# A change to a kernel

A Trainium2 kernel in raw Bass. Each change is traced through the code before it is run; then its result is given, and at the end why.

## The inputs

From the reference program:

~~~python
kernel_name = 'mk_rec_standalone_d1_rec_r8_3a41ec'
~~~

The reference program's inputs, by name, type and shape:

~~~text
r_x: float32 [512, 32, 128]
r_noise: float32 [512, 32, 8]
L0_rec_ln1_w: float32 [128]
L0_rec_ln1_b: float32 [128]
L0_rec_ln2_w: float32 [128]
L0_rec_ln2_b: float32 [128]
L0_rec_Wq: float32 [4, 128, 32]
L0_rec_Wk: float32 [4, 128, 32]
L0_rec_Wv: float32 [4, 128, 32]
L0_rec_Wo: float32 [128, 128]
L0_rec_bo: float32 [128]
L0_rec_Wr: float32 [128, 8]
L0_rec_br: float32 [8]
L0_rec_Wn: float32 [128, 8]
L0_rec_bn: float32 [8]
L0_rec_Wsk: float32 [128, 1]
L0_rec_bsk: float32 [1]
L0_rec_W1: float32 [8, 128, 512]
L0_rec_b1: float32 [8, 512]
L0_rec_W2: float32 [8, 512, 128]
L0_rec_b2: float32 [8, 128]
~~~

## The kernel

This version passes the check below. Parts that the changes do not touch are left out, as marked.

~~~python
from contextlib import ExitStack
import concourse.bass as bass
from concourse import mybir
ALU = mybir.AluOpType
ACT = mybir.ActivationFunctionType
AX = mybir.AxisListType
F32 = mybir.dt.float32
F32R = mybir.dt.float32r
BF16 = mybir.dt.bfloat16
U32 = mybir.dt.uint32
P = 128
EPS = 1e-5
NEG = -1e30
def wait(eng, sem, value):
    if not (isinstance(value, int) and value <= 0):
        eng.wait_ge(sem, value)
def build(nc, x, noise, ln1_w, ln1_b, ln2_w, ln2_b, Wq, Wk, Wv, Wo, bo, Wr, br, Wn, bn, Wsk, bsk,
          W1, b1, W2, b2, out):
    B, T, C = x.shape
    H, _, HS = Wq.shape
    E, _, HF = W1.shape
    K = 2
    N = B * T
    J = 4
    G = J * P
    NG = N // G
    NB = P // T
    CH = HF // P
    MG = K * N // G + E
    ER = N + G
    RW = 132
    LW = 96
    NL = 2 * E + 1
    FAR = 1 << 24
    BLANKS = 5
    SCALE = float(C) ** -0.5
# ... lines 37 to 40 left out
    rows = nc.dram_tensor("expert_rows", [E * ER + BLANKS * G, RW], F32, kind="Internal").ap()
    results = nc.dram_tensor("expert_results", [K * N, C], F32, kind="Internal").ap()
    results_t = results.rearrange("(n p k) c -> p n k c", k=K, p=P)
    wsplit1 = nc.dram_tensor("split_weights1", [E * P, 2 * HF + CH], F32, kind="Internal").ap()
    wsplit2 = nc.dram_tensor("split_weights2", [E * P, 2 * HF + 1], F32, kind="Internal").ap()
    ctx = ExitStack()
    with ctx:
        def sb(name, shape, dt=F32):
            return ctx.enter_context(nc.sbuf_tensor(name, shape, dt))
        def sem(name):
            return ctx.enter_context(nc.semaphore(name))
        ident = sb("ident", [P, P])
        before = sb("before", [P, P], BF16)
        ones = sb("ones", [P, P], BF16)
# ... lines 55 to 69 left out
        norm1 = sb("norm1", [C, 2])
        norm2 = sb("norm2", [C, 2])
        one = sb("one", [P, 1])
        xres = sb("xres", [P, N // P, C])
        noise_sb = sb("noise_sb", [P, N // P, E])
        gates = sb("gates", [P, N // P, K])
        keep = sb("keep", [P, N // P])
        gdiff = sb("gdiff", [P, N // P])
        gexp = sb("gexp", [P, N // P])
        gden = sb("gden", [P, N // P])
        gfirst = sb("gfirst", [P, N // P])
        gsecond = sb("gsecond", [P, N // P])
        fill = sb("fill", [P, E + 1])
        stats = sb("stats", [P, 2, J, 6])
        moments = sb("moments", [P, 2, J, 2])
        var_eps = sb("var_eps", [P, 2, J])
        log_var = sb("log_var", [P, 2, J])
        rstd0 = sb("rstd0", [P, 2, J])
        newt_a = sb("newt_a", [P, 2, J])
        newt_b = sb("newt_b", [P, 2, J])
        rstd = sb("rstd", [P, 2, J])
        shift = sb("shift", [P, 2, J])
# ... lines 92 to 109 left out
        spl = sb("spl", [P, J, E])
        nsp = sb("nsp", [P, J, E])
        noisy = sb("noisy", [P, J, E])
        top = sb("top", [P, J, 8])
        top_i = sb("top_i", [P, J, 8], U32)
        top_f = sb("top_f", [P, K, J])
        hot = sb("hot", [P, K, J, E + 1])
        hot_any = sb("hot_any", [P, J, E + 1], BF16)
        rowno = sb("rowno", [P, J, E + 1])
        rowhot = sb("rowhot", [P, K, J, E + 1])
        rows_of = sb("rows_of", [P, 2, K * J], U32)
        token = sb("token", [P, K, J])
# ... lines 122 to 139 left out
        fill_u = sb("fill_u", [P, E], U32)
        region_no = sb("region_no", [P, E])
        count = sb("count", [P, E])
# ... lines 143 to 163 left out
        ps = ctx.enter_context(nc.psum_tensor("ps", [P, 8, 512], F32))
        s_x_in0 = sem("x_in0")
        s_x_in1 = sem("x_in1")
        s_qkv_in = sem("qkv_in")
        s_consts_in = sem("consts_in")
# ... lines 169 to 178 left out
        s_noise_in = sem("noise_in")
# ... lines 180 to 194 left out
        s_norm = sem("norm")
        s_norm_log = sem("norm_log")
        s_norm_r0 = sem("norm_r0")
        s_z1 = sem("z1_made")
        s_z2 = sem("z2_made")
        s_z1T_made = sem("z1T_made")
        s_hT_made = sem("hT_made")
# ... lines 202 to 222 left out
        s_route = sem("route")
        s_noise_abs = sem("noise_abs")
        s_noise_exp = sem("noise_exp")
        s_noise_log = sem("noise_log")
        s_rank_made = sem("rank_made")
        s_token_next = sem("token_next")
        s_pay_made = sem("pay_made")
        s_word_made = sem("word_made")
        s_sent0 = sem("sent0")
        s_sent1 = sem("sent1")
        s_table = sem("table")
        s_fill_u = sem("fill_u")
        s_gate_exp = sem("gate_exp")
        s_gate = sem("gate")
        s_pads_out = sem("pads_out")
        s_zeros_set = sem("zeros_set")
        s_results_zeroed = sem("results_zeroed")
# ... lines 240 to 283 left out
        res_out = [s_res_out0, s_res_out1, s_res_out2, s_res_out3]
        f_in, f_out = [s_f_in0, s_f_in1, s_f_in2, s_f_in3], [s_f_out0, s_f_out1, s_f_out2, s_f_out3]
        Y_BANKS = (4, 7)
        NORM = 7
        ROUTE = 14
        E1 = E + 1
        BIAS = 6
        SENT = 16 * K * J
        QKV = 16 * 5
        CONSTS = 16 * 6
        TABLE = 16
        pay_u = pay[:].bitcast(U32)
        blank_u = blank[:].bitcast(U32)
        def pair(n, par, per):
            if isinstance(n, int):
                return (n // 2) * per
            return n * (per // 2) - par * (per // 2)
        def quad(n, slot, per):
            if isinstance(n, int):
                return (n // 4) * per
            return n * (per // 4) - slot * (per // 4)
        def blocks(eng, body):
            eng.wait_ge(s_table, TABLE)
            used = eng.value_load(blocks_more[0:1, 0:1], min_val=0, max_val=MG - 4) + 4
            for i in range(4):
                body(i, i)
            with eng.Fori(4, MG - 3, 4) as i:
                with eng.If(i < used):
                    for d in range(4):
                        body(i + d, d)
            return used
        def tiles(a, n):
            return a[:, bass.ds(n * J, J), :]
        def tile(a, n, j):
            return a[:, bass.ds(n * J + j, 1), :]
        def pipeline(eng, step):
            for t in range(-2, 5):
                step(t, t % 2)
            with eng.Fori(5, NG - 4, 2) as t:
                step(t, 1)
                step(t + 1, 0)
            for t in range(NG - 3, NG + 3):
                step(t, t % 2)
        def apart(eng, *waits):
            known = [(q, v if isinstance(v, int) else eng.to_reg(v)) for q, v in waits]
            if not all(isinstance(v, int) for _, v in known):
                eng.wait_ge(s_pool_consts, 1)
            for q, v in known:
                wait(eng, q, v)
        def live(n):
            return not isinstance(n, int) or 0 <= n < NG
        def splits(t):
            return (2 * (t + 2), 2 * (t + 2) + 1) if isinstance(t, int) and t < 2 else ()
        def has(i):
            return not isinstance(i, int) or i >= 0
        def upto(n):
            return min(n, NG) if isinstance(n, int) else n
# ... lines 341 to 343 left out
            def load_x(n, par):
                apart(sp, (s_z1, n - 1))
                sp.dma_start(tiles(xres, n), xt[:, bass.ds(n * J, J), :]).then_inc(x_in[par], 16)
            def zero_results(n):
                sp.dma_start(results[bass.ds(n * K * G, K * G), :].rearrange("(p r) c -> p r c", p=P),
                             zeros[:].unsqueeze(1).to_broadcast([P, K * J, C])).then_inc(s_results_zeroed, 16)
            def load_raw(e):
                slot = e % 4
                wait(sp, s_cut_low, e - 3)
                sp.dma_start(raws[slot][:, 0:HF], W1[e]).then_inc(raw_in[slot], 16)
                sp.dma_start(raws[slot][:, HF:2 * HF].rearrange("p (k c) -> p k c", c=C),
                             W2[e].rearrange("(k p) c -> p k c", p=P)).then_inc(raw_in[slot], 16)
            def store_cut(e):
                sp.wait_ge(s_cut_low, e + 1)
                for w, split in enumerate((wsplit1, wsplit2)):
                    sp.dma_start(split[e * P:(e + 1) * P, 0:2 * HF], wcut[e % 4][:, w].bitcast(F32)
                                 ).then_inc(cut_out[e % 4], 16)
# ... lines 361 to 428 left out
            def load_block(i, slot):
                row = sp.value_load(rows_at[0:1, bass.ds(i, 1)], min_val=0, max_val=E * ER + (BLANKS - 1) * G)
                at = sp.value_load(weights_at[0:1, bass.ds(i, 1)], min_val=0, max_val=(E - 1) * P)
                apart(sp, (s_x32_made, i - 3),
                          (s_words_kept, i - 3))
                sp.dma_start(xg[slot], rows[bass.ds(row, G), :].rearrange("(p j) c -> p j c", j=J)
                             ).then_inc(e_in[slot], 16)
                apart(sp, (s_yT_made, i - 3))
                sp.dma_start(w1x[:, slot].bitcast(F32), wsplit1[bass.ds(at, P), :]).then_inc(w1_in[slot], 16)
                sp.dma_start(w2x[:, slot].bitcast(F32), wsplit2[bass.ds(at, P), :]).then_inc(w2_in[slot], 16)
# ... lines 439 to 441 left out
            def load_results(n, slot):
                apart(sp, (s_f_made, n - 3))
                sp.dma_start(yin[slot], results_t[:, bass.ds(n * J, J), :, :]).then_inc(f_in[slot], 16)
# ... lines 445 to 450 left out
        def _(pe):
            def transposes(to, of, ready):
                for j in range(J):
                    m = nc.tensor.transpose(to[:, j * P:(j + 1) * P], of[:, j], ident[:])
                m.then_inc(ready, 1)
            def step(t, par):
# ... lines 457 to 503 left out
                    m.then_inc(s_o_made, 1)
                n = t - 3
                if live(n):
                    pe.wait_ge(s_route, n * ROUTE + 10)
                    wait(pe, s_route, n * ROUTE)
                    for j in range(J):
                        rank = ps[:, 7, 384 + j * E1:384 + (j + 1) * E1]
                        nc.tensor.matmul(rank, before[:], hot_any[:, j, :], start=True, stop=(j == 0))
                        for i in range(j):
                            nc.tensor.matmul(rank, ones[:], hot_any[:, i, :], start=False, stop=(i == j - 1))
                    for j in range(J):
                        m = nc.tensor.matmul(ps[:, 7, 384 + J * E1:384 + (J + 1) * E1], ones[:], hot_any[:, j, :],
                                             start=(j == 0), stop=(j == J - 1))
# ... lines 517 to 543 left out
                n = t - 2
                if live(n):
                    pe.wait_ge(s_nT_made, n + 1)
                    wait(pe, s_route, n * ROUTE - 2)
                    nc.tensor.matmul(ps[:, 7, 0:J * LW].rearrange("p (j l) -> p j l", j=J), ones[:],
                                     bias3[:, 0:LW].unsqueeze(1).to_broadcast([P, J, LW]),
                                     start=True, stop=False)
# ... lines 551 to 556 left out
            def rows_in(i, slot):
                pe.wait_ge(e_in[slot], quad(i, slot, 16) + 16)
                wait(pe, s_x32_made, i)
                transposes(ps[:, 5, :], xg[slot][:, :, 0:C], s_xgT_made)
            def rows_out(i):
                wait(pe, s_yT_made, i + 1)
                wait(pe, s_yrow_copied, i)
                transposes(ps[:, 6, :], yT[:].rearrange("c (j p) -> c j p", j=J), s_yrow_made)
            def first_layer(i, slot, c):
                par = slot % 2
                w_hi = w1x[:, slot, c * P:(c + 1) * P]
                w_lo = w1x[:, slot, HF + c * P:HF + (c + 1) * P]
                if c == 0:
                    pe.wait_ge(s_x_lo, i + 1)
                    pe.wait_ge(w1_in[slot], quad(i, slot, 16) + 16)
                wait(pe, s_h_hi, (i - 1) * CH + c + 1)
                nc.tensor.matmul(ps[:, c, :], w_hi, xhi[:, par], start=True, stop=False)
                nc.tensor.matmul(ps[:, c, :], w_hi, xlo[:, par], start=False, stop=False)
                nc.tensor.matmul(ps[:, c, :], w_lo, xhi[:, par], start=False, stop=True).then_inc(s_h_made, 1)
            def second_layer(i, slot, c):
                w_hi = w2x[:, slot, c * P:(c + 1) * P]
                w_lo = w2x[:, slot, HF + c * P:HF + (c + 1) * P]
                if c == 0:
                    pe.wait_ge(w2_in[slot], quad(i, slot, 16) + 16)
                    wait(pe, s_yT_made, i - 1)
                pe.wait_ge(s_h_lo, i * CH + c + 1)
                bank = Y_BANKS[slot % 2]
                nc.tensor.matmul(ps[:, bank, :], w_hi, hhi[:, c], start=(c == 0), stop=False)
                nc.tensor.matmul(ps[:, bank, :], w_lo, hhi[:, c], start=False, stop=False)
                nc.tensor.matmul(ps[:, bank, :], w_hi, hlo[:, c], start=False, stop=(c == CH - 1)).then_inc(s_y_part, 1)
            def experts(i, slot):
                for c in range(CH):
                    if has(i - 1):
                        second_layer(i - 1, (slot - 1) % 4, c)
                    first_layer(i, slot, c)
                    if c == 0 and has(i - 2):
                        rows_out(i - 2)
                    if c == 1:
                        rows_in(i + 1, (slot + 1) % 4)
# ... lines 596 to 606 left out
        def _(act):
            def norm_rows(z, which, n):
                for j in range(J):
                    m = nc.scalar.activation(z[:, j:j + 1], tile(xres, n, j), ACT.Identity,
                                             bias=shift[:, which, j:j + 1], scale=rstd[:, which, j:j + 1])
                return m
            def step(t, par):
                odd = 1 - par
                n = t - 3
                if live(n):
                    act.wait_ge(s_logits_made, n + 1)
                    logit = ps[:, 7, 0:J * LW].rearrange("p (j l) -> p j l", j=J)
                    nc.scalar.activation(nabs[:], logit[:, :, E:2 * E], ACT.Abs).then_inc(s_noise_abs, 1)
                    act.wait_ge(s_noise_abs, n + 1)
                    nc.scalar.activation(nexp[:], nabs[:], ACT.Exp, scale=-1.0).then_inc(s_noise_exp, 1)
                    act.wait_ge(s_noise_exp, n + 1)
                    nc.scalar.activation(nlog[:], nexp[:], ACT.Ln, bias=one[:]).then_inc(s_noise_log, 1)
                n = t + 1
                if live(n):
                    act.wait_ge(s_z1T_made, n + 1)
                    wait(act, s_v_made, n)
                    if isinstance(n, int) and n == 0:
                        act.wait_ge(s_qkv_in, QKV)
                    nc.scalar.activation(hT[:], ps[:, 4, :], ACT.Identity, bias=norm1[:, 1:2],
                                         scale=norm1[:, 0:1]).then_inc(s_hT_made, 1)
                which = slice(0 if live(t + 2) else 1, 2 if live(t - 2) else 1)
                if live(t + 2) or live(t - 2):
                    act.wait_ge(s_norm, (t + 2) * NORM + 3)
                    nc.scalar.activation(log_var[:, which], var_eps[:, which], ACT.Ln).then_inc(s_norm_log, 1)
                    act.wait_ge(s_norm_log, t + 3)
                    nc.scalar.activation(rstd0[:, which], log_var[:, which], ACT.Exp, scale=-0.5).then_inc(s_norm_r0, 1)
                n = t + 2
                if live(n):
                    act.wait_ge(s_norm, (t + 3) * NORM)
                    wait(act, s_z1T_made, n - 1)
                    norm_rows(z1[:, par], 0, n).then_inc(s_z1, 1)
# ... lines 643 to 668 left out
                if live(n):
                    act.wait_ge(s_z2T_made, n + 1)
                    wait(act, s_logits_made, n)
                    if isinstance(n, int) and n == 0:
                        act.wait_ge(s_consts_in, CONSTS)
                    nc.scalar.activation(nT[:], ps[:, 6, :], ACT.Identity, bias=norm2[:, 1:2],
                                         scale=norm2[:, 0:1]).then_inc(s_nT_made, 1)
                n = t + 1
                if live(n):
# ... lines 678 to 682 left out
                if live(n):
                    wait(act, sent[par], pair(n, par, SENT))
                    if isinstance(n, int) and n == 0:
                        act.wait_ge(s_pay_zeroed, 1)
                    nc.scalar.activation(pay[:, par, :, :, 0:C], z2[:, par].unsqueeze(1).to_broadcast([P, K, J, C]),
                                         ACT.Copy).then_inc(s_pay_made, 1)
                for e in splits(t):
                    slot = e % 4
                    act.wait_ge(raw_in[slot], 32 * (e // 4 + 1))
                    wait(act, cut_out[slot], 32 * (e // 4))
# ... lines 693 to 695 left out
            act.wait_ge(s_pool_consts, 1)
            pipeline(nc.scalar, step)
            act.wait_ge(s_route, NG * ROUTE)
            nc.scalar.activation(gexp[:], gdiff[:], ACT.Exp).then_inc(s_gate_exp, 1)
            def affine_rows(i):
                act.wait_ge(s_xgT_made, i + 1)
                wait(act, s_x_lo, i)
                nc.scalar.activation(x32[:], ps[:, 5, :], ACT.Identity, bias=norm2[:, 1:2],
                                     scale=norm2[:, 0:1]).then_inc(s_x32_made, 1)
            def experts(i, slot):
                for c in range(CH):
                    act.wait_ge(s_h_made, i * CH + c + 1)
                    wait(act, s_h_lo, i * CH + c - 1)
                    b1_c = w1x[:, slot, 2 * HF + c:2 * HF + c + 1].bitcast(F32)
                    nc.scalar.activation(h32[:, c % 2], ps[:, c, :], ACT.Relu, bias=b1_c).then_inc(s_h32_made, 1)
                    wait(act, s_y_part, (i - 1) * CH + c + 1)
                    nc.scalar.activation(hhi[:, c], ps[:, c, :], ACT.Relu, bias=b1_c).then_inc(s_h_hi, 1)
                    if c == 1:
                        affine_rows(i + 1)
            affine_rows(0)
            blocks(nc.scalar, experts)
            def store(n, slot):
                act.wait_ge(s_f_made, n + 1)
                act.dma_start(out_t[:, bass.ds(n * J, J), :], fin[slot]).then_inc(f_out[slot], 16)
# ... lines 720 to 724 left out
        @block.vector
        def _(dve):
            ev = nc.vector
            def make_masks():
                dve.wait_ge(s_pool_consts, 1)
                ev.tensor_reduce(causal[:], in_batch[:].rearrange("p b u -> p u b"), AX.X, ALU.add).then_inc(s_causal_made, 1)
                dve.wait_ge(s_causal_made, 1)
                ev.tensor_copy(mask16[:], causal[:].unsqueeze(1).to_broadcast([P, J, T])).then_inc(s_mask16, 1)
                ev.tensor_copy(ident16[:], ident[:]).then_inc(s_mask16, 1)
            def cut_biases():
                dve.wait_ge(s_biases_in, 16 * 4)
                ev.tensor_copy(bias_h[:], bias_f[:]).then_inc(s_bias_cut, 1)
                dve.wait_ge(s_bias_cut, 1)
                ev.tensor_copy(bias3[0:1], bias_h[0:1]).then_inc(s_bias_cut, 1)
                ev.tensor_tensor(bias_r[:], bias_f[:], bias_h[:], ALU.subtract).then_inc(s_bias_cut, 1)
                dve.wait_ge(s_bias_cut, 3)
                ev.tensor_copy(bias_h[:], bias_r[:]).then_inc(s_bias_cut, 1)
                dve.wait_ge(s_bias_cut, 4)
                ev.tensor_copy(bias3[32:33], bias_h[32:33]).then_inc(s_bias_cut, 1)
                ev.tensor_tensor(bias3[64:65], bias_r[64:65], bias_h[64:65], ALU.subtract).then_inc(s_bias_cut, 1)
            def step(t, par):
# ... lines 746 to 754 left out
                if norms:
# ... lines 756 to 766 left out
                    for w, n in norms:
                        for j in range(J):
                            m = ev.bn_aggr(moments[:, w, j], stats[:, w, j])
                    m.then_inc(s_norm, 1)
                if norms:
                    dve.wait_ge(s_norm, base + 2)
                    ev.tensor_scalar(var_eps[:, which], moments[:, which, :, 1], EPS, None, ALU.add).then_inc(s_norm, 1)
                if isinstance(t, int) and t == -2:
                    make_masks()
                if isinstance(t, int) and t == -1:
                    cut_biases()
                n = t - 3
                if live(n):
                    logit = ps[:, 7, 0:J * LW].rearrange("p (j l) -> p j l", j=J)
                    dve.wait_ge(s_noise_log, n + 1)
                    ev.tensor_scalar(keep[:, bass.ds(n * J, J)], logit[:, :, 2 * E], 0.0, None,
                                     ALU.is_le).then_inc(s_route, 1)
                    if isinstance(n, int) and n == 0:
                        dve.wait_ge(s_noise_in, 16)
                    ev.scalar_tensor_tensor(spl[:], logit[:, :, E:2 * E], 0.0, nlog[:], ALU.max,
                                            ALU.add).then_inc(s_route, 1)
                    dve.wait_ge(s_route, n * ROUTE + 2)
                    ev.tensor_tensor(nsp[:], spl[:], tiles(noise_sb, n), ALU.mult).then_inc(s_route, 1)
                    dve.wait_ge(s_route, n * ROUTE + 3)
                    ev.tensor_tensor(noisy[:], nsp[:], logit[:, :, 0:E], ALU.add).then_inc(s_route, 1)
                if norms:
                    dve.wait_ge(s_norm_r0, t + 3)
                    ev.tensor_tensor(newt_a[:, which], rstd0[:, which], rstd0[:, which], ALU.mult).then_inc(s_norm, 1)
                    dve.wait_ge(s_norm, base + 4)
                    ev.scalar_tensor_tensor(newt_b[:, which], newt_a[:, which], -0.5, var_eps[:, which], ALU.mult,
                                            ALU.mult).then_inc(s_norm, 1)
                    dve.wait_ge(s_norm, base + 5)
                    ev.scalar_tensor_tensor(rstd[:, which], newt_b[:, which], 1.5, rstd0[:, which], ALU.add,
                                            ALU.mult).then_inc(s_norm, 1)
                    dve.wait_ge(s_norm, base + 6)
                    ev.scalar_tensor_tensor(shift[:, which], moments[:, which, :, 0], -1.0, rstd[:, which], ALU.mult,
                                            ALU.mult).then_inc(s_norm, 1)
                n = t
                if live(n):
# ... lines 806 to 810 left out
                    ev.tensor_tensor(sc_m[:], sc, smax[:].unsqueeze(3).to_broadcast([P, H, J, T]),
                                     ALU.subtract).then_inc(s_s_less, 1)
                n = t - 3
                if live(n):
                    apart(dve, (s_route, n * ROUTE + 4))
                    for j in range(J):
                        m = ev.max(top[:, j], noisy[:, j])
                    m.then_inc(s_route, 1)
                    apart(dve, (s_route, n * ROUTE + 5))
                    for j in range(J):
                        m = ev.max_index(top_i[:, j], top[:, j], noisy[:, j])
                    m.then_inc(s_route, 1)
                    ev.tensor_tensor(gdiff[:, bass.ds(n * J, J)], top[:, :, 1], top[:, :, 0],
                                     ALU.subtract).then_inc(s_route, 1)
                    dve.wait_ge(s_route, n * ROUTE + 6)
                    ev.scalar_tensor_tensor(top_f[:], top_i[:, :, 0:K].rearrange("p j k -> p k j"), 1.0,
                                            keep[:, bass.ds(n * J, J)].unsqueeze(1).to_broadcast([P, K, J]),
                                            ALU.add, ALU.mult).then_inc(s_route, 1)
                    dve.wait_ge(s_route, n * ROUTE + 8)
                    ev.tensor_tensor(hot[:].rearrange("p k j e -> p (k j) e"),
                                     top_f[:].rearrange("p k j -> p (k j)").unsqueeze(2).to_broadcast([P, K * J, E1]),
                                     expert_no[:].unsqueeze(1).to_broadcast([P, K * J, E1]),
                                     ALU.is_equal).then_inc(s_route, 1)
                    dve.wait_ge(s_route, n * ROUTE + 9)
                    wait(dve, s_rank_made, n)
                    ev.tensor_tensor(hot_any[:], hot[:, 0], hot[:, 1], ALU.add).then_inc(s_route, 1)
                n = t
                if live(n):
                    dve.wait_ge(s_exp_made, n + 1)
                    ev.tensor_reduce(psum_row[:], probs[:], AX.X, ALU.add).then_inc(s_p_sum, 1)
                n = t - 3
                if live(n):
                    dve.wait_ge(s_rank_made, n + 1)
                    ev.tensor_tensor(rowno[:], ps[:, 7, 384:384 + J * E1].rearrange("p (j e) -> p j e", e=E1),
                                     fill[:].unsqueeze(1).to_broadcast([P, J, E1]), ALU.add).then_inc(s_route, 1)
                n = t
                if live(n):
                    dve.wait_ge(s_p_sum, n + 1)
                    ev.reciprocal(prec[:], psum_row[:]).then_inc(s_p_inv, 1)
                n = t - 3
                if live(n):
                    dve.wait_ge(s_route, n * ROUTE + 11)
                    ev.tensor_tensor(fill[:], fill[:], ps[:, 7, 384 + J * E1:384 + (J + 1) * E1],
                                     ALU.add).then_inc(s_route, 1)
                    ev.tensor_tensor(rowhot[:], hot[:], rowno[:].unsqueeze(1).to_broadcast([P, K, J, E1]),
                                     ALU.mult).then_inc(s_route, 1)
                n = t
                if live(n):
                    dve.wait_ge(s_p_inv, n + 1)
                    ev.tensor_tensor(pn[:], probs[:], prec[:].unsqueeze(3).to_broadcast([P, H, J, T]),
                                     ALU.mult).then_inc(s_p_norm, 1)
                n = t - 3
                if live(n):
                    dve.wait_ge(s_route, n * ROUTE + 13)
                    wait(dve, sent[odd], pair(n, odd, SENT))
                    with nc.allow_low_precision(reason="whole numbers below 2**24 + 1"):
                        ev.tensor_reduce(rows_of[:, odd].rearrange("p (k j) -> p k j", k=K), rowhot[:], AX.X,
# ... lines 868 to 873 left out
                                 pn[:].rearrange("p h j t -> p (h j t)")).then_inc(s_pT_made, 1)
            pipeline(nc.vector, step)
            dve.wait_ge(s_route, NG * ROUTE)
            ev.tensor_copy(fill_u[:], fill[:, 1:E1]).then_inc(s_fill_u, 1)
            ev.tensor_tensor(count[:], fill[:, 1:E1], region_no[:], ALU.subtract).then_inc(s_table, 1)
            dve.wait_ge(s_table, 1)
            ev.tensor_tensor(over[:], count[:].unsqueeze(2).to_broadcast([P, E, NG]),
                             steps512[:].unsqueeze(1).to_broadcast([P, E, NG]), ALU.is_gt).then_inc(s_table, 1)
            dve.wait_ge(s_table, 2)
            ev.tensor_reduce(blocks_of[:], over[:], AX.X, ALU.add).then_inc(s_table, 1)
# ... lines 884 to 907 left out
            ev.tensor_scalar(fours_sum[:], fours_sum[:], 1.0, 4.0, ALU.max, ALU.mult).then_inc(s_table, 1)
            dve.wait_ge(s_table, 15)
            ev.tensor_scalar(blocks_more[:], fours_sum[:], -4.0, None, ALU.add).then_inc(s_table, 1)
            dve.wait_ge(s_gate_exp, 1)
            ev.tensor_scalar(gden[:], gexp[:], 1.0, None, ALU.add).then_inc(s_gate, 1)
            dve.wait_ge(s_gate, 1)
            ev.reciprocal(gfirst[:], gden[:]).then_inc(s_gate, 1)
            dve.wait_ge(s_gate, 2)
            ev.tensor_tensor(gates[:, :, 0], gfirst[:], keep[:], ALU.mult).then_inc(s_gate, 1)
            ev.tensor_tensor(gsecond[:], gexp[:], gfirst[:], ALU.mult).then_inc(s_gate, 1)
            dve.wait_ge(s_gate, 4)
            ev.tensor_tensor(gates[:, :, 1], gsecond[:], keep[:], ALU.mult).then_inc(s_gate, 1)
            dve.wait_ge(s_gate, 5)
            def split_rows(i, par):
                dve.wait_ge(s_x32_made, i + 1)
                wait(dve, s_h_made, (i - 1) * CH)
                ev.tensor_copy(xhi[:, par], x32[:]).then_inc(s_x_hi, 1)
                dve.wait_ge(s_x_hi, i + 1)
                ev.tensor_tensor(xlo[:, par], x32[:], xhi[:, par].bitcast(F32), ALU.subtract).then_inc(s_x_lo, 1)
            def copy_yT(i, slot):
                dve.wait_ge(s_y_part, (i + 1) * CH)
                wait(dve, s_yrow_made, i)
                ev.tensor_scalar(yT[:], ps[:, Y_BANKS[slot % 2], :], w2x[:, slot, 2 * HF:2 * HF + 1].bitcast(F32), None,
                                 ALU.add).then_inc(s_yT_made, 1)
            def copy_rows(i, slot):
                dve.wait_ge(s_yrow_made, i + 1)
                wait(dve, res_out[slot], quad(i, slot, 16 * J))
                ev.tensor_copy(yrow[slot].rearrange("p j c -> p (j c)"), ps[:, 6, :]).then_inc(s_yrow_copied, 1)
            def keep_words(i, slot):
                dve.wait_ge(e_in[slot], quad(i, slot, 16) + 16)
                wait(dve, res_out[slot], quad(i, slot, 16 * J))
                ev.tensor_copy(words[:, slot], xg[slot][:, :, C].bitcast(U32)).then_inc(s_words_kept, 1)
# ... lines 940 to 977 left out
        def _(pool):
# ... lines 979 to 985 left out
            g.memset(below[:], 1.0).then_inc(s_mask_set, 1)
            g.memset(ones[:], 1.0)
            g.memset(one[:], 1.0)
            g.memset(zeros[:], 0.0).then_inc(s_zeros_set, 1)
            g.iota(expert_no[:], [[1, E1]], base=0, channel_multiplier=0, allow_small_or_imprecise_dtypes=True)
            g.iota(fill[:, 1:E1], [[ER, E]], base=0, channel_multiplier=0, allow_small_or_imprecise_dtypes=True)
            g.memset(fill[:, 0:1], float(FAR))
            g.iota(region_no[:], [[ER, E]], base=0, channel_multiplier=0, allow_small_or_imprecise_dtypes=True)
            g.iota(steps512[:], [[G, NG]], base=0, channel_multiplier=0, allow_small_or_imprecise_dtypes=True)
            g.iota(fours[:], [[4, MG // 4]], base=0, channel_multiplier=0, allow_small_or_imprecise_dtypes=True)
# ... lines 996 to 1039 left out
            def scatter(i, slot):
                apart(pool, (s_yrow_copied, i + 1))
                for j in range(J):
                    g.indirect_dma_start(results, bass.IndirectOffsetOnAxis(
                        ap=words[:, slot, j:j + 1], axis=0),
                        yrow[slot][:, j, :], None, bounds_check=K * N - 1,
                        oob_is_err=False).then_inc(res_out[slot], 16)
            def experts(i, slot):
                if has(i - 2):
                    scatter(i - 2, (slot - 2) % 4)
# ... lines 1050 to 1053 left out
_INS = ['r_x', 'r_noise', 'L0_rec_ln1_w', 'L0_rec_ln1_b', 'L0_rec_ln2_w', 'L0_rec_ln2_b', 'L0_rec_Wq', 'L0_rec_Wk',
        'L0_rec_Wv', 'L0_rec_Wo', 'L0_rec_bo', 'L0_rec_Wr', 'L0_rec_br', 'L0_rec_Wn', 'L0_rec_bn', 'L0_rec_Wsk',
        'L0_rec_bsk', 'L0_rec_W1', 'L0_rec_b1', 'L0_rec_W2', 'L0_rec_b2']
def kernel(**inputs):
# ... lines 1058 to 1063 left out
    for name in _INS:
        a = _np.ascontiguousarray(inputs[name])
        arrays[f"in_{name}"] = a
        args.append(nc.dram_tensor(f"in_{name}", a.shape, _mybir.dt.from_np(a.dtype), kind="ExternalInput").ap())
    out = nc.dram_tensor("out_0", inputs['r_x'].shape, _mybir.dt.float32, kind="ExternalOutput").ap()
# ... lines 1069 to 1072 left out
~~~

## The check

Each version is built for the chip and then run in the instruction-level simulator with its race detector on. The run must end, and the outputs must be finite and agree with the reference within bounds. A version can fail by a data race, a semaphore race, a deadlock, NaN or inf, wrong values, a read of memory that it has not written, or a refusal by the build. The simulator fills memory that was never written with NaN and refuses most reads of bytes that still belong to an earlier tile.

## Change 1, to the kernel above

~~~diff
--- before.py
+++ after.py
@@ -73,19 +73,16 @@
         xres = sb("xres", [P, N // P, C])
         noise_sb = sb("noise_sb", [P, N // P, E])
         gates = sb("gates", [P, N // P, K])
-        keep = sb("keep", [P, N // P])
         gdiff = sb("gdiff", [P, N // P])
         gexp = sb("gexp", [P, N // P])
         gden = sb("gden", [P, N // P])
-        gfirst = sb("gfirst", [P, N // P])
-        gsecond = sb("gsecond", [P, N // P])
         fill = sb("fill", [P, E + 1])
         stats = sb("stats", [P, 2, J, 6])
         moments = sb("moments", [P, 2, J, 2])
-        var_eps = sb("var_eps", [P, 2, J])
+        eps = sb("eps", [P, 1])
         log_var = sb("log_var", [P, 2, J])
         rstd0 = sb("rstd0", [P, 2, J])
-        newt_a = sb("newt_a", [P, 2, J])
+        half_sq = sb("half_sq", [P, 2, J])
         newt_b = sb("newt_b", [P, 2, J])
         rstd = sb("rstd", [P, 2, J])
         shift = sb("shift", [P, 2, J])
@@ -111,11 +108,13 @@
         nsp = sb("nsp", [P, J, E])
         noisy = sb("noisy", [P, J, E])
         top = sb("top", [P, J, 8])
+        top2 = sb("top2", [P, N // P, K])
+        skip_sign = sb("skip_sign", [P, J])
+        ones_row = sb("ones_row", [1, P])
         top_i = sb("top_i", [P, J, 8], U32)
         top_f = sb("top_f", [P, K, J])
         hot = sb("hot", [P, K, J, E + 1])
         hot_any = sb("hot_any", [P, J, E + 1], BF16)
-        rowno = sb("rowno", [P, J, E + 1])
         rowhot = sb("rowhot", [P, K, J, E + 1])
         rows_of = sb("rows_of", [P, 2, K * J], U32)
         token = sb("token", [P, K, J])
@@ -195,6 +194,8 @@
         s_norm = sem("norm")
         s_norm_log = sem("norm_log")
         s_norm_r0 = sem("norm_r0")
+        s_norm_sq = sem("norm_sq")
+        s_norm_signs = sem("norm_signs")
         s_z1 = sem("z1_made")
         s_z2 = sem("z2_made")
         s_z1T_made = sem("z1T_made")
@@ -224,6 +225,8 @@
         s_noise_abs = sem("noise_abs")
         s_noise_exp = sem("noise_exp")
         s_noise_log = sem("noise_log")
+        s_skip_sign = sem("skip_sign")
+        s_top_kept = sem("top_kept")
         s_rank_made = sem("rank_made")
         s_token_next = sem("token_next")
         s_pay_made = sem("pay_made")
@@ -233,6 +236,7 @@
         s_table = sem("table")
         s_fill_u = sem("fill_u")
         s_gate_exp = sem("gate_exp")
+        s_gate_diff = sem("gate_diff")
         s_gate = sem("gate")
         s_pads_out = sem("pads_out")
         s_zeros_set = sem("zeros_set")
@@ -284,8 +288,9 @@
         res_out = [s_res_out0, s_res_out1, s_res_out2, s_res_out3]
         f_in, f_out = [s_f_in0, s_f_in1, s_f_in2, s_f_in3], [s_f_out0, s_f_out1, s_f_out2, s_f_out3]
         Y_BANKS = (4, 7)
-        NORM = 7
-        ROUTE = 14
+        NORM = 5
+        SQRT_HALF = 0.5 ** 0.5
+        ROUTE = 11
         E1 = E + 1
         BIAS = 6
         SENT = 16 * K * J
@@ -504,13 +509,16 @@
                     m.then_inc(s_o_made, 1)
                 n = t - 3
                 if live(n):
-                    pe.wait_ge(s_route, n * ROUTE + 10)
+                    pe.wait_ge(s_route, n * ROUTE + 8)
                     wait(pe, s_route, n * ROUTE)
+                    nc.tensor.matmul(ps[:, 7, 384:384 + J * E1].rearrange("p (j e) -> p j e", e=E1), ones_row[:],
+                                     fill[0:1].unsqueeze(1).to_broadcast([1, J, E1]), start=True, stop=False)
                     for j in range(J):
                         rank = ps[:, 7, 384 + j * E1:384 + (j + 1) * E1]
-                        nc.tensor.matmul(rank, before[:], hot_any[:, j, :], start=True, stop=(j == 0))
+                        nc.tensor.matmul(rank, before[:], hot_any[:, j, :], start=False, stop=False)
                         for i in range(j):
-                            nc.tensor.matmul(rank, ones[:], hot_any[:, i, :], start=False, stop=(i == j - 1))
+                            nc.tensor.matmul(rank, ones[:], hot_any[:, i, :], start=False,
+                                             stop=(i == j - 1 and j == J - 1))
                     for j in range(J):
                         m = nc.tensor.matmul(ps[:, 7, 384 + J * E1:384 + (J + 1) * E1], ones[:], hot_any[:, j, :],
                                              start=(j == 0), stop=(j == J - 1))
@@ -544,7 +552,7 @@
                 n = t - 2
                 if live(n):
                     pe.wait_ge(s_nT_made, n + 1)
-                    wait(pe, s_route, n * ROUTE - 2)
+                    wait(pe, s_route, n * ROUTE - 1)
                     nc.tensor.matmul(ps[:, 7, 0:J * LW].rearrange("p (j l) -> p j l", j=J), ones[:],
                                      bias3[:, 0:LW].unsqueeze(1).to_broadcast([P, J, LW]),
                                      start=True, stop=False)
@@ -617,6 +625,8 @@
                     act.wait_ge(s_logits_made, n + 1)
                     logit = ps[:, 7, 0:J * LW].rearrange("p (j l) -> p j l", j=J)
                     nc.scalar.activation(nabs[:], logit[:, :, E:2 * E], ACT.Abs).then_inc(s_noise_abs, 1)
+                    wait(act, s_route, (n - 1) * ROUTE + 6)
+                    nc.scalar.activation(skip_sign[:], logit[:, :, 2 * E], ACT.Sign).then_inc(s_skip_sign, 1)
                     act.wait_ge(s_noise_abs, n + 1)
                     nc.scalar.activation(nexp[:], nabs[:], ACT.Exp, scale=-1.0).then_inc(s_noise_exp, 1)
                     act.wait_ge(s_noise_exp, n + 1)
@@ -626,15 +636,19 @@
                     act.wait_ge(s_z1T_made, n + 1)
                     wait(act, s_v_made, n)
                     if isinstance(n, int) and n == 0:
-                        act.wait_ge(s_qkv_in, QKV)
+                        act.wait_ge(s_norm_signs, 1)
                     nc.scalar.activation(hT[:], ps[:, 4, :], ACT.Identity, bias=norm1[:, 1:2],
                                          scale=norm1[:, 0:1]).then_inc(s_hT_made, 1)
                 which = slice(0 if live(t + 2) else 1, 2 if live(t - 2) else 1)
                 if live(t + 2) or live(t - 2):
-                    act.wait_ge(s_norm, (t + 2) * NORM + 3)
-                    nc.scalar.activation(log_var[:, which], var_eps[:, which], ACT.Ln).then_inc(s_norm_log, 1)
+                    act.wait_ge(s_norm, (t + 2) * NORM + 2)
+                    nc.scalar.activation(log_var[:, which], moments[:, which, :, 1], ACT.Ln,
+                                         bias=eps[:]).then_inc(s_norm_log, 1)
                     act.wait_ge(s_norm_log, t + 3)
                     nc.scalar.activation(rstd0[:, which], log_var[:, which], ACT.Exp, scale=-0.5).then_inc(s_norm_r0, 1)
+                    act.wait_ge(s_norm_r0, t + 3)
+                    nc.scalar.activation(half_sq[:, which], rstd0[:, which], ACT.Square,
+                                         scale=SQRT_HALF).then_inc(s_norm_sq, 1)
                 n = t + 2
                 if live(n):
                     act.wait_ge(s_norm, (t + 3) * NORM)
@@ -670,7 +684,7 @@
                     act.wait_ge(s_z2T_made, n + 1)
                     wait(act, s_logits_made, n)
                     if isinstance(n, int) and n == 0:
-                        act.wait_ge(s_consts_in, CONSTS)
+                        act.wait_ge(s_norm_signs, 2)
                     nc.scalar.activation(nT[:], ps[:, 6, :], ACT.Identity, bias=norm2[:, 1:2],
                                          scale=norm2[:, 0:1]).then_inc(s_nT_made, 1)
                 n = t + 1
@@ -686,6 +700,10 @@
                         act.wait_ge(s_pay_zeroed, 1)
                     nc.scalar.activation(pay[:, par, :, :, 0:C], z2[:, par].unsqueeze(1).to_broadcast([P, K, J, C]),
                                          ACT.Copy).then_inc(s_pay_made, 1)
+                n = t - 3
+                if live(n):
+                    act.wait_ge(s_route, n * ROUTE + 4)
+                    nc.scalar.activation(tiles(top2, n), top[:, :, 0:K], ACT.Copy).then_inc(s_top_kept, 1)
                 for e in splits(t):
                     slot = e % 4
                     act.wait_ge(raw_in[slot], 32 * (e // 4 + 1))
@@ -696,6 +714,7 @@
             act.wait_ge(s_pool_consts, 1)
             pipeline(nc.scalar, step)
             act.wait_ge(s_route, NG * ROUTE)
+            act.wait_ge(s_gate_diff, 1)
             nc.scalar.activation(gexp[:], gdiff[:], ACT.Exp).then_inc(s_gate_exp, 1)
             def affine_rows(i):
                 act.wait_ge(s_xgT_made, i + 1)
@@ -725,6 +744,9 @@
         @block.vector
         def _(dve):
             ev = nc.vector
+            def turn_scale(norm, loaded, value):
+                dve.wait_ge(loaded, value)
+                ev.tensor_scalar(norm[:, 0:1], norm[:, 0:1], -1.0, None, ALU.mult).then_inc(s_norm_signs, 1)
             def make_masks():
                 dve.wait_ge(s_pool_consts, 1)
                 ev.tensor_reduce(causal[:], in_batch[:].rearrange("p b u -> p u b"), AX.X, ALU.add).then_inc(s_causal_made, 1)
@@ -768,37 +790,32 @@
                         for j in range(J):
                             m = ev.bn_aggr(moments[:, w, j], stats[:, w, j])
                     m.then_inc(s_norm, 1)
-                if norms:
-                    dve.wait_ge(s_norm, base + 2)
-                    ev.tensor_scalar(var_eps[:, which], moments[:, which, :, 1], EPS, None, ALU.add).then_inc(s_norm, 1)
                 if isinstance(t, int) and t == -2:
+                    turn_scale(norm1, s_qkv_in, QKV)
                     make_masks()
                 if isinstance(t, int) and t == -1:
+                    turn_scale(norm2, s_consts_in, CONSTS)
                     cut_biases()
                 n = t - 3
                 if live(n):
                     logit = ps[:, 7, 0:J * LW].rearrange("p (j l) -> p j l", j=J)
                     dve.wait_ge(s_noise_log, n + 1)
-                    ev.tensor_scalar(keep[:, bass.ds(n * J, J)], logit[:, :, 2 * E], 0.0, None,
-                                     ALU.is_le).then_inc(s_route, 1)
                     if isinstance(n, int) and n == 0:
                         dve.wait_ge(s_noise_in, 16)
                     ev.scalar_tensor_tensor(spl[:], logit[:, :, E:2 * E], 0.0, nlog[:], ALU.max,
                                             ALU.add).then_inc(s_route, 1)
+                    dve.wait_ge(s_route, n * ROUTE + 1)
+                    ev.tensor_tensor(nsp[:], spl[:], tiles(noise_sb, n), ALU.mult).then_inc(s_route, 1)
                     dve.wait_ge(s_route, n * ROUTE + 2)
-                    ev.tensor_tensor(nsp[:], spl[:], tiles(noise_sb, n), ALU.mult).then_inc(s_route, 1)
-                    dve.wait_ge(s_route, n * ROUTE + 3)
                     ev.tensor_tensor(noisy[:], nsp[:], logit[:, :, 0:E], ALU.add).then_inc(s_route, 1)
                 if norms:
-                    dve.wait_ge(s_norm_r0, t + 3)
-                    ev.tensor_tensor(newt_a[:, which], rstd0[:, which], rstd0[:, which], ALU.mult).then_inc(s_norm, 1)
+                    dve.wait_ge(s_norm_sq, t + 3)
+                    ev.scalar_tensor_tensor(newt_b[:, which], moments[:, which, :, 1], EPS, half_sq[:, which], ALU.add,
+                                            ALU.mult).then_inc(s_norm, 1)
+                    dve.wait_ge(s_norm, base + 3)
+                    ev.scalar_tensor_tensor(rstd[:, which], newt_b[:, which], -1.5, rstd0[:, which], ALU.add,
+                                            ALU.mult).then_inc(s_norm, 1)
                     dve.wait_ge(s_norm, base + 4)
-                    ev.scalar_tensor_tensor(newt_b[:, which], newt_a[:, which], -0.5, var_eps[:, which], ALU.mult,
-                                            ALU.mult).then_inc(s_norm, 1)
-                    dve.wait_ge(s_norm, base + 5)
-                    ev.scalar_tensor_tensor(rstd[:, which], newt_b[:, which], 1.5, rstd0[:, which], ALU.add,
-                                            ALU.mult).then_inc(s_norm, 1)
-                    dve.wait_ge(s_norm, base + 6)
                     ev.scalar_tensor_tensor(shift[:, which], moments[:, which, :, 0], -1.0, rstd[:, which], ALU.mult,
                                             ALU.mult).then_inc(s_norm, 1)
                 n = t
@@ -812,47 +829,43 @@
                                      ALU.subtract).then_inc(s_s_less, 1)
                 n = t - 3
                 if live(n):
-                    apart(dve, (s_route, n * ROUTE + 4))
+                    apart(dve, (s_route, n * ROUTE + 3),
+                               (s_top_kept, n))
                     for j in range(J):
                         m = ev.max(top[:, j], noisy[:, j])
                     m.then_inc(s_route, 1)
-                    apart(dve, (s_route, n * ROUTE + 5))
+                    apart(dve, (s_route, n * ROUTE + 4))
                     for j in range(J):
                         m = ev.max_index(top_i[:, j], top[:, j], noisy[:, j])
                     m.then_inc(s_route, 1)
-                    ev.tensor_tensor(gdiff[:, bass.ds(n * J, J)], top[:, :, 1], top[:, :, 0],
-                                     ALU.subtract).then_inc(s_route, 1)
+                    apart(dve, (s_route, n * ROUTE + 5),
+                               (s_skip_sign, n + 1))
+                    ev.scalar_tensor_tensor(top_f[:], skip_sign[:].unsqueeze(1).to_broadcast([P, K, J]), float(E),
+                                            top_i[:, :, 0:K].rearrange("p j k -> p k j"),
+                                            ALU.mult, ALU.max).then_inc(s_route, 1)
                     dve.wait_ge(s_route, n * ROUTE + 6)
-                    ev.scalar_tensor_tensor(top_f[:], top_i[:, :, 0:K].rearrange("p j k -> p k j"), 1.0,
-                                            keep[:, bass.ds(n * J, J)].unsqueeze(1).to_broadcast([P, K, J]),
-                                            ALU.add, ALU.mult).then_inc(s_route, 1)
-                    dve.wait_ge(s_route, n * ROUTE + 8)
                     ev.tensor_tensor(hot[:].rearrange("p k j e -> p (k j) e"),
                                      top_f[:].rearrange("p k j -> p (k j)").unsqueeze(2).to_broadcast([P, K * J, E1]),
                                      expert_no[:].unsqueeze(1).to_broadcast([P, K * J, E1]),
                                      ALU.is_equal).then_inc(s_route, 1)
-                    dve.wait_ge(s_route, n * ROUTE + 9)
+                    dve.wait_ge(s_route, n * ROUTE + 7)
                     wait(dve, s_rank_made, n)
                     ev.tensor_tensor(hot_any[:], hot[:, 0], hot[:, 1], ALU.add).then_inc(s_route, 1)
                 n = t
                 if live(n):
                     dve.wait_ge(s_exp_made, n + 1)
                     ev.tensor_reduce(psum_row[:], probs[:], AX.X, ALU.add).then_inc(s_p_sum, 1)
-                n = t - 3
-                if live(n):
-                    dve.wait_ge(s_rank_made, n + 1)
-                    ev.tensor_tensor(rowno[:], ps[:, 7, 384:384 + J * E1].rearrange("p (j e) -> p j e", e=E1),
-                                     fill[:].unsqueeze(1).to_broadcast([P, J, E1]), ALU.add).then_inc(s_route, 1)
                 n = t
                 if live(n):
                     dve.wait_ge(s_p_sum, n + 1)
                     ev.reciprocal(prec[:], psum_row[:]).then_inc(s_p_inv, 1)
                 n = t - 3
                 if live(n):
-                    dve.wait_ge(s_route, n * ROUTE + 11)
+                    dve.wait_ge(s_rank_made, n + 1)
                     ev.tensor_tensor(fill[:], fill[:], ps[:, 7, 384 + J * E1:384 + (J + 1) * E1],
                                      ALU.add).then_inc(s_route, 1)
-                    ev.tensor_tensor(rowhot[:], hot[:], rowno[:].unsqueeze(1).to_broadcast([P, K, J, E1]),
+                    ev.tensor_tensor(rowhot[:], hot[:], ps[:, 7, 384:384 + J * E1].rearrange(
+                        "p (j e) -> p j e", e=E1).unsqueeze(1).to_broadcast([P, K, J, E1]),
                                      ALU.mult).then_inc(s_route, 1)
                 n = t
                 if live(n):
@@ -861,7 +874,7 @@
                                      ALU.mult).then_inc(s_p_norm, 1)
                 n = t - 3
                 if live(n):
-                    dve.wait_ge(s_route, n * ROUTE + 13)
+                    dve.wait_ge(s_route, n * ROUTE + 10)
                     wait(dve, sent[odd], pair(n, odd, SENT))
                     with nc.allow_low_precision(reason="whole numbers below 2**24 + 1"):
                         ev.tensor_reduce(rows_of[:, odd].rearrange("p (k j) -> p k j", k=K), rowhot[:], AX.X,
@@ -874,8 +887,8 @@
                                  pn[:].rearrange("p h j t -> p (h j t)")).then_inc(s_pT_made, 1)
             pipeline(nc.vector, step)
             dve.wait_ge(s_route, NG * ROUTE)
-            ev.tensor_copy(fill_u[:], fill[:, 1:E1]).then_inc(s_fill_u, 1)
-            ev.tensor_tensor(count[:], fill[:, 1:E1], region_no[:], ALU.subtract).then_inc(s_table, 1)
+            ev.tensor_copy(fill_u[:], fill[:, 0:E]).then_inc(s_fill_u, 1)
+            ev.tensor_tensor(count[:], fill[:, 0:E], region_no[:], ALU.subtract).then_inc(s_table, 1)
             dve.wait_ge(s_table, 1)
             ev.tensor_tensor(over[:], count[:].unsqueeze(2).to_broadcast([P, E, NG]),
                              steps512[:].unsqueeze(1).to_broadcast([P, E, NG]), ALU.is_gt).then_inc(s_table, 1)
@@ -908,16 +921,15 @@
             ev.tensor_scalar(fours_sum[:], fours_sum[:], 1.0, 4.0, ALU.max, ALU.mult).then_inc(s_table, 1)
             dve.wait_ge(s_table, 15)
             ev.tensor_scalar(blocks_more[:], fours_sum[:], -4.0, None, ALU.add).then_inc(s_table, 1)
+            dve.wait_ge(s_top_kept, NG)
+            ev.tensor_tensor(gdiff[:], top2[:, :, 1], top2[:, :, 0], ALU.subtract).then_inc(s_gate_diff, 1)
             dve.wait_ge(s_gate_exp, 1)
             ev.tensor_scalar(gden[:], gexp[:], 1.0, None, ALU.add).then_inc(s_gate, 1)
             dve.wait_ge(s_gate, 1)
-            ev.reciprocal(gfirst[:], gden[:]).then_inc(s_gate, 1)
+            ev.reciprocal(gates[:, :, 0], gden[:]).then_inc(s_gate, 1)
             dve.wait_ge(s_gate, 2)
-            ev.tensor_tensor(gates[:, :, 0], gfirst[:], keep[:], ALU.mult).then_inc(s_gate, 1)
-            ev.tensor_tensor(gsecond[:], gexp[:], gfirst[:], ALU.mult).then_inc(s_gate, 1)
-            dve.wait_ge(s_gate, 4)
-            ev.tensor_tensor(gates[:, :, 1], gsecond[:], keep[:], ALU.mult).then_inc(s_gate, 1)
-            dve.wait_ge(s_gate, 5)
+            ev.tensor_tensor(gates[:, :, 1], gexp[:], gates[:, :, 0], ALU.mult).then_inc(s_gate, 1)
+            dve.wait_ge(s_gate, 3)
             def split_rows(i, par):
                 dve.wait_ge(s_x32_made, i + 1)
                 wait(dve, s_h_made, (i - 1) * CH)
@@ -986,10 +998,12 @@
             g.memset(below[:], 1.0).then_inc(s_mask_set, 1)
             g.memset(ones[:], 1.0)
             g.memset(one[:], 1.0)
+            g.memset(eps[:], EPS)
             g.memset(zeros[:], 0.0).then_inc(s_zeros_set, 1)
             g.iota(expert_no[:], [[1, E1]], base=0, channel_multiplier=0, allow_small_or_imprecise_dtypes=True)
-            g.iota(fill[:, 1:E1], [[ER, E]], base=0, channel_multiplier=0, allow_small_or_imprecise_dtypes=True)
-            g.memset(fill[:, 0:1], float(FAR))
+            g.iota(fill[:, 0:E], [[ER, E]], base=0, channel_multiplier=0, allow_small_or_imprecise_dtypes=True)
+            g.memset(fill[:, E:E1], float(FAR))
+            g.memset(ones_row[:], 1.0)
             g.iota(region_no[:], [[ER, E]], base=0, channel_multiplier=0, allow_small_or_imprecise_dtypes=True)
             g.iota(steps512[:], [[G, NG]], base=0, channel_multiplier=0, allow_small_or_imprecise_dtypes=True)
             g.iota(fours[:], [[4, MG // 4]], base=0, channel_multiplier=0, allow_small_or_imprecise_dtypes=True)
~~~

### Trace

1. The diff in order.
   - Buffers: `keep`, `gfirst`, `gsecond`, `var_eps`, `newt_a` and `rowno` go. `eps`, `half_sq`, `top2`, `skip_sign` and `ones_row` come.
   - Semaphores: five new ones. NORM goes 7→5 and ROUTE 14→11.
   - PE: an fp32 matmul puts `fill` into bank 7 columns 384..384+J*E1, and the rank matmuls become start=False. Two route waits are renumbered.
   - ACT: Sign into `skip_sign`, Ln with bias `eps`, Square, and a copy of `top` into `top2`. Its waits move to `s_norm_signs`, and it gains a wait on `s_gate_diff`.
   - DVE: norm scales are negated, the Newton step changes sign, the routing chain is shortened, `rowhot` reads PSUM, and `gdiff` and the gates are rebuilt.
   - Pool: `fill` is shifted by one column, with FAR in column E; new memsets.

2. Count of `s_route` per tile: spl 1, nsp 2, noisy 3, max 4, max_index 5, top_f 6, hot 7, hot_any 8, fill 9, rowhot 10, rows_of 11. The last increment is in left-out text; the old sum of 14 already included it. Waits: nsp at +1, noisy at +2, max at +3, max_index at +4, top_f at +5, hot at +6, hot_any at +7, PE at +8, rows_of at +10. Each names the producer of what it reads. The final `NG * ROUTE` is consistent.

3. Count of `s_norm`: bn_stats 1 (left out), aggr 2, newt_b 3, rstd 4, shift 5. ACT reads `moments` after `(t + 2) * NORM + 2`. At t=-2 that is 2, and DVE then waits `s_norm_sq` 1, so the Ln that read `moments` is behind it. At t=-1 the ACT wait is 7 and `s_norm_sq` must be 2. Could the next bn_aggr overwrite `moments` under the Ln? DVE passes `s_norm_sq, t + 3` first, and the Square comes after the Ln through two waits. ACT rewrites `half_sq` and `rstd0` only after a later `s_norm` value, which includes their DVE readers.

4. Does removing the `s_norm_r0` wait expose `rstd` and `shift` to ACT's row activations from the previous step? Those stand ahead of the next Ln, Exp and Square on ACT, whose queue is strict FIFO by the Trainium skill's "Sequencer and Instruction Queues" material on engines and queues. The new wait is on the Square, later than the old one, so the guard is no weaker.

5. Algebra: half_sq = 0.5·r0². newt_b = (var+EPS)·half_sq, and rstd = (newt_b−1.5)·r0, which is the negative of the true value. shift = −mean·rstd, so z is minus the normalized row. `turn_scale` negates `norm1[:, 0:1]` and `norm2[:, 0:1]`. The consumers hT, nT and `affine_rows` all use those scales, and pay carries the negative z2 into `affine_rows`. The signs agree.

6. `turn_scale` ordering: norm1 is changed after QKV and norm2 after CONSTS. ACT waits `s_norm_signs` 1 and 2, and DVE increments in that order. The ACT waits it replaces are covered transitively. Could DVE now hang at t=-2, before its Newton step, if `s_qkv_in` loads stand behind a `load_x` that needs `s_z1`? The SP issue order is left out, so only a residual risk remains.

7. `eps` and `ones_row` are set by Pool beside the other constants. ACT starts with `act.wait_ge(s_pool_consts, 1)`. PE reaches `ones_row` after `s_route` 8, and DVE has waited for `s_pool_consts` by then. The exact increment point is left out, but `expert_no` and `fill`, set after `eps`, need it too; `ones_row` comes right after `fill`.

8. `skip_sign`: ACT writes tile n after `(n - 1) * ROUTE + 6`, once top_f n−1 has read it. For n=0 the wait is negative and skipped; n=1 waits 6; n=2 waits 17. DVE waits `s_skip_sign, n + 1`. Values: sign +1 gives max(E, index)=E; sign −1 or 0 gives the index. That is the old `is_le` rule with column E as the skip column.

9. Could ACT's Sign read bank 7 while DVE reads it for spl? The skill's "PSUM — Partial Sum Buffer" counts even read against read on one bank as a collision. DVE waits `s_noise_log, n + 1`. That Ln is the third ACT instruction behind the Sign on a strict FIFO queue, with waits on nabs and nexp in between, so the Sign has finished reading. PE's rank write to bank 7 waits for +8, which follows the `s_skip_sign` wait at +6.

10. Rank matmuls: the first has start=True over J*E1 columns, K=1, fp32 operands on partition 0. It clears the bank's bits and sets its own columns. The `before` and `ones` matmuls with start=False then add. j=0 gets one, j=1 two, j=3 four; stop comes at j=3, i=2. The count group then starts with j=0 and clears bits only, not data, so the ranks stay. "PSUM — Partial Sum Buffer" supports both readings. Columns end at 384+5·E1; the passing code used the same span.

11. `fill` hazards: PE reads `fill[0:1]` at +8 of tile n, and the update of n−1 was (n−1)·11+9. DVE rewrites `fill` after `s_rank_made, n + 1`, behind all rank matmuls, whose completions the skill gives in program order. Every partition of `fill` is equal: iota with multiplier 0, then counts through `ones`. FAR plus ranks may round, but stays beyond any table row.

12. The removed rowno wait: `rowhot` reads PSUM after `s_rank_made, n + 1`, issued ahead of fill. It has one PSUM input, with hot in SBUF. PE's next logits matmul waits n·11−1 = (n−1)·11+10, the count of rowhot. That is the last DVE reader of the bank, so the PSUM write is closed; −2 would have been short.

13. `top`: DVE writes tile n after `s_top_kept, n`, and ACT copies after n·11+4. Cycle? ACT's copy for n−1 stands in step t−1 and needs DVE max of step t−1. Printed ACT waits of step t−1 name work of step t−1 or before, so none points to DVE's step t. The lines left out of `step` cannot be checked.

14. Gates: DVE waits `s_top_kept, NG`, makes `gdiff`, and ACT waits `s_gate_diff` 1. The printed table chain needs nothing from ACT. s_gate: gden 1, gates0 2, gates1 3, then wait 3. `keep` no longer zeroes skipped gates; skipped tokens go to FAR and are not scattered, and `zero_results` writes their rows with zeros, so a finite gate times zero matches the old value. Combine is left out.

15. Table: `fill[:, 0:E]` minus `region_no` matches the shifted iota. Space shrinks by N/P words, rowno and two small tiles against 512 bytes for `ones_row`; there is no growth.

16. No printed line yields a fault. The riskiest new access is `rowhot` reading ranks directly from bank 7, closed by `s_rank_made, n + 1` before it and `n * ROUTE - 1` after it. The remaining risk lies in unprinted waits and load order. The forecast is a pass.

Verdict before the run: it passes the check (chance of passing: 80 in 100).

### Result

The version passed the check. It also gave the right result on a Trainium2 chip.

## Why change 1 passed

A near version failed with a data race:

~~~text
PsumBankConflict: PSUM bank conflict (core 0): DVE READ(ps) and the earlier Activation READ(ps) both use PSUM bank 7, partitions 0-31, and nothing orders them: the earlier instruction is Activation instruction #74 and engine DVE is only synchronized with Activation instructions through #73.
Prior Instruction I-3363 : ACT Activation out=[dt.float32@skip_sign_set:[[4, 128], [1, 4]]] in=[dt.float32@ps_set+3600:[[4096, 128], [96, 4]], 0, 1, 0] func=ActivationFunctionType.Sign  update:S[skip_sign]++1
[cut]
~~~

From that version to this one:

~~~diff
--- before.py
+++ after.py
@@ -516,7 +516,8 @@
                     for j in range(J):
                         rank = ps[:, 7, 384 + j * E1:384 + (j + 1) * E1]
-                        nc.tensor.matmul(rank, before[:], hot_any[:, j, :], start=False, stop=(j == 0))
+                        nc.tensor.matmul(rank, before[:], hot_any[:, j, :], start=False, stop=False)
                         for i in range(j):
-                            nc.tensor.matmul(rank, ones[:], hot_any[:, i, :], start=False, stop=(i == j - 1))
+                            nc.tensor.matmul(rank, ones[:], hot_any[:, i, :], start=False,
+                                             stop=(i == j - 1 and j == J - 1))
                     for j in range(J):
                         m = nc.tensor.matmul(ps[:, 7, 384 + J * E1:384 + (J + 1) * E1], ones[:], hot_any[:, j, :],
@@ -625,10 +626,10 @@
                     logit = ps[:, 7, 0:J * LW].rearrange("p (j l) -> p j l", j=J)
                     nc.scalar.activation(nabs[:], logit[:, :, E:2 * E], ACT.Abs).then_inc(s_noise_abs, 1)
+                    wait(act, s_route, (n - 1) * ROUTE + 6)
+                    nc.scalar.activation(skip_sign[:], logit[:, :, 2 * E], ACT.Sign).then_inc(s_skip_sign, 1)
                     act.wait_ge(s_noise_abs, n + 1)
                     nc.scalar.activation(nexp[:], nabs[:], ACT.Exp, scale=-1.0).then_inc(s_noise_exp, 1)
                     act.wait_ge(s_noise_exp, n + 1)
                     nc.scalar.activation(nlog[:], nexp[:], ACT.Ln, bias=one[:]).then_inc(s_noise_log, 1)
-                    wait(act, s_route, (n - 1) * ROUTE + 6)
-                    nc.scalar.activation(skip_sign[:], logit[:, :, 2 * E], ACT.Sign).then_inc(s_skip_sign, 1)
                 n = t + 1
                 if live(n):
~~~

The easiest place to break is bank 7 at routing. ACT's Sign reads `logit[:, :, 2 * E]` there, and DVE's `spl` instruction soon reads `logit[:, :, E:2 * E]` in the same bank. In that block DVE's only wait on ACT before it is `dve.wait_ge(s_noise_log, n + 1)`, raised by the Ln (for tile 0 it also waits for the noise load). Here the Sign is issued before the Exp and that Ln. The Trainium skill's "PSUM — Partial Sum Buffer" calls ScalarE's queue strict FIFO, so the Ln's increment covers the Sign.

In the near version the Sign stood after the Ln and raised only `s_skip_sign`, which DVE awaits much later, before `top_f`. The message matches: the Sign is Activation instruction #74, DVE is synchronized only through #73, likely the Ln. The DVE reader is not named; `spl` is likely.

Two reads suffice: the message reports READ against READ on one bank and partitions, and that skill page says such pairs collide on the chip too. The near version's chip behaviour is not run. The diff's change of `stop` flags does not bear on the race in this message, which names only DVE and Activation.

The trace in hindsight. The forecast was right. Step 9 decided it: it asked about the Sign against `spl` and closed it with `s_noise_log` and queue order. Its count is false: "the third ACT instruction behind the Sign" should be the second (Exp, then Ln). Step 4 credits strict FIFO to "Sequencer and Instruction Queues"; that section gives depths, and the statement is in "PSUM — Partial Sum Buffer". Step 16 named `rowhot` as riskiest, while the near failure was at the Sign. The pass settles the doubts on load order in step 6 and on hidden waits in step 13 for the simulated run. Steps 7, 13 and 14 rested partly on left-out lines.

To carry over. When an added ACT instruction reads a PSUM bank × quadrant that DVE reads next, check that the increment DVE awaits comes from that instruction, from a later activation or a drain on ACT's queue, or from any instruction issued after a wait for one of these; reads against reads count.
